# A change to a kernel

A Trainium2 kernel in raw Bass. Each change is traced through the code before it is run; then its result is given, and at the end why.

## The inputs

From the reference program:

~~~python
kernel_name = 'mk_adaln_ffn_d2_seqx_r4_3d198b'
~~~

The reference program's inputs, by name, type and shape:

~~~text
x: float32 [32, 64, 1024]
cond_128: float32 [32, 128]
fside_S_0: float32 [64]
L0_cond_W0: float32 [128, 128]
L0_cond_b0: float32 [128]
L0_cond_W1: float32 [128, 128]
L0_cond_b1: float32 [128]
L0_cond_W2: float32 [128, 8]
L0_cond_b2: float32 [8]
L0_cond_weight: float32 [8, 64, 64, 1]
L0_cond_bias_k: float32 [8, 64]
L0_ffn_weight: float32 [1024, 1024]
L0_ffn_bias: float32 [1024]
L0_ffn_gate_w: float32 [8, 1024]
L0_ffn_in_channel_scale: float32 [8, 1024]
L0_ffn_out_channel_scale: float32 [8, 1024]
L1_cond_weight: float32 [64, 16, 9]
L1_cond_c_weight: float32 [64, 128]
L1_ffn_W: float32 [1024, 1024]
L1_ffn_b: float32 [1024]
L1_ffn_Wq: float32 [256, 1024]
L1_ffn_Wk: float32 [256, 1024]
L1_ffn_A: float32 [8, 16, 1024]
L1_ffn_Bm: float32 [8, 1024, 16]
~~~

## The kernel

This version passes the check below. Parts that the changes do not touch are left out, as marked.

~~~python
from contextlib import ExitStack
import concourse.bass as bass
from concourse import mybir
F32 = mybir.dt.float32
F32R = mybir.dt.float32r
ALU = mybir.AluOpType
ACT = mybir.ActivationFunctionType
AX = mybir.AxisListType
P = 128
B, S, H = 32, 64, 1024
TILES = B * S // P
PAIRS = TILES // 2
L8 = H // P
HALF = 512
E = 8
K8 = 8
R = 16
DK = 32
GROUPS, CG, TAPS = 4, 16, 9
NBG = 2 * GROUPS
NB = P + 1
NQK = 2 * E * DK
NA = E * R
NH = (NQK + NA) // 2
NW = 2 * NH + HALF
C_W0, C_W1, C_W2 = 0, 128, 256
C_CW, C_CT, C_B0, C_B1 = 264, 328, 360, 361
C_GATE, C_ID = 362, 426
# ... lines 29 to 38 stand in the diff
    aggb_row = rows_dram[0:1].rearrange("a b s -> a (b s)")
    ctx_row = rows_dram[1:2].rearrange("a b s -> a (b s)")
    ctx = ExitStack()
    with ctx:
        def sb(name, shape, dt=F32):
            return ctx.enter_context(nc.sbuf_tensor(name, shape, dt))
        def sem(name):
            return ctx.enter_context(nc.semaphore(name))
        def sems(name):
            return [sem(f"{name}{p}") for p in range(2)]
        cst = sb("cst", [P, C_END])
        rws = sb("rws", [64, R_END])
        late = sb("late", [P, 2 * L8 * HALF], F32R)
        early = sb("early", [P, 2, L8, NW], F32R)
        lora = sb("lora", [P, 2, H], F32R)
        band = sb("band", [P, 2 * GROUPS, P])
        late_raw = sb("late_raw", [P, 2, H])
        stage = sb("stage", [P, 2, NW])
        scale_w = sb("scale_w", [64, H], F32R)
# ... lines 58 to 64 stand in the diff
        routing_t = sb("routing_t", [64, P], F32R)
        gate = sb("gate", [P, 64])
        qk = sb("qk", [P, 2, NQK // 2])
        wh = sb("wh", [P, NA])
        wh_t = sb("wh_t", [P, 2, P], F32R)
# ... lines 70 to 88 stand in the diff
        consts_loaded = sem("consts_loaded")
        rows_loaded = sem("rows_loaded")
        mix_loaded = sem("mix_loaded")
        scales_loaded = sem("scales_loaded")
        bias0_loaded = sem("bias0_loaded")
        bias1_loaded = sem("bias1_loaded")
        x_loaded = sems("x_loaded")
        aggb_loaded = sems("aggb_loaded")
        ctx_loaded = sems("ctx_loaded")
        stage_loaded = sems("stage_loaded")
        stage_hi = sems("stage_hi")
        stage_lo = sems("stage_lo")
        rows_stored = sem("rows_stored")
        mlp_done = sem("mlp_done")
        mlp_act = sem("mlp_act")
        ctx_done = sem("ctx_done")
        att_step = sem("att_step")
        att_exp = sem("att_exp")
        att_turned = sem("att_turned")
# ... lines 108 to 121 stand in the diff
        y_done = sem("y_done")
        y_biased = sem("y_biased")
        logits_done = sem("logits_done")
        gate_max = sem("gate_max")
        gate_exp = sem("gate_exp")
        gate_rcp = sem("gate_rcp")
        gate_prob = sem("gate_prob")
        routing_zeroed = sem("routing_zeroed")
# ... lines 130 to 144 left out
        pads_zeroed = sem("pads_zeroed")
# ... lines 146 to 163 left out
        band_loaded = sem("band_loaded")
        late_loaded = [sem(f"late_loaded{k}") for k in range(4)]
# ... lines 166 to 172 left out
        def tile_rows(dram, t):
            return dram[bass.ds(t * P, P), :]
        @block.sync
        def _(sp):
            def load_x(i, p):
                sp.dma_start(xs[:, p, :], tile_rows(x, 2 * i + p)).then_inc(x_loaded[p], 16)
            def load_row(row, i, p, loaded):
                src = row[0:1, bass.ds((2 * i + p) * P, P)]
                sp.dma_start(row_bc[:, p, :], src.broadcast_to([P, P])).then_inc(loaded[p], 16)
            def load_stage(p, src, n):
# ... lines 183 to 208 stand in the diff
            def load_next(i, p, both):
                sp.wait_ge(xb_ready, both)
# ... lines 211 to 224 stand in the diff
            last = PAIRS - 1
            for p in range(2):
                sp.wait_ge(y_biased, 4 * last + 2 * p + 2)
                load_row(ctx_row, 0, p, ctx_loaded)
            def load_raw(i, p):
                sp.wait_ge(x1_stored[p], 16 * (i + 1))
                src = tile_rows(x1_dram, 2 * i + p).rearrange("(n c) (l q) -> l c n q", c=CG, l=L8)
                half = L8 // 2
                for lo in range(2):
                    for l in range(half):
                        part = (lo * half + l) * CG
                        at = 1 - lo
                        sp.dma_start(raw[part:part + CG, p, :, at:at + P],
                                     src[(1 - lo) * half + l]).then_inc(raw_loaded[p], 16)
            sp.wait_ge(pads_zeroed, 2)
            load_raw(0, 0)
            load_raw(0, 1)
            sp.wait_ge(xb_ready, 2 * TILES)
            sp.dma_start(bias_bc[:, :], bias1.broadcast_to([P, H])).then_inc(bias1_loaded, 16)
            sp.dma_start(xs[:, 0, :], late_pairs[3]).then_inc(late_loaded[3], 16)
            store_x1(last, 0, 4 * last + 2)
            store_x1(last, 1, 4 * last + 4)
            def load_resid(i, p):
                sp.dma_start(resid[:, p, :], tile_rows(x1_dram, 2 * i + p)).then_inc(resid_loaded[p], 16)
# ... lines 249 to 251 left out
            def store_out(i, p, both):
                sp.wait_ge(out_ready, both)
                sp.dma_start(tile_rows(out, 2 * i + p), resid[:, p, :]).then_inc(out_stored[p], 16)
            with sp.Fori(0, PAIRS - 1) as i:
                for p in range(2):
# ... lines 257 to 259 left out
                    load_row(ctx_row, i + 1, p, ctx_loaded)
# ... lines 261 to 263 left out
            store_out(last, 0, 4 * last + 2)
            for h in range(2):
                sp.wait_ge(out_ready, 4 * last + 3 + h)
                cols = slice(h * HALF, (h + 1) * HALF)
                sp.dma_start(tile_rows(out, TILES - 1)[:, cols], resid[:, 1, cols]).then_inc(out_stored[1], 16)
# ... lines 269 to 271 left out
        def _(pe):
            mm = nc.tensor.matmul
            pe.wait_ge(consts_loaded, 16)
            mm(bank[0][:, 0:B], cst[:, C_W0:C_W0 + P], cst[:, C_CT:C_CT + B], start=True, stop=True).then_inc(mlp_done, 1)
            mm(bank[1][0:B, 0:S], cst[:, C_CT:C_CT + B], cst[:, C_CW:C_CW + S], start=True, stop=True).then_inc(ctx_done, 1)
            pe.wait_ge(mlp_act, 1)
# ... lines 278 to 304 stand in the diff
                    if c % 4 == 0:
                        pe.wait_ge(y_biased, 4 * i + 2 * p + 1 + c // 4)
                    last = mm(bank[2][:, 0:E], y_t[:, c, :], cst[:, C_GATE + c * E:C_GATE + (c + 1) * E],
                              start=(c == 0), stop=(c == L8 - 1))
                last.then_inc(logits_done, 1)
            def turn_routing(i, p):
                pe.wait_ge(routing_ready, 2 * i + p + 1)
                nc.tensor.transpose(bank[3][:, 0:P], routing[:, :, :, :].bitcast(F32).rearrange("p a b e -> p (a b e)"),
                                    ident).then_inc(routing_turned, 1)
            def product_in_scale(i, p):
                pe.wait_ge(routing_copied, 2 * i + p + 1)
                for h in range(2):
                    for c in range(4):
                        at = (4 * h + c) * P
                        last = mm(bank[2 + h][:, c * P:(c + 1) * P], scale_w[0:32, at:at + P], routing_t[0:32, :],
                                  start=True, stop=True)
                    last.then_inc(in_scale_done, 1)
            def product_out_scale():
                for h in range(2):
                    mm(bank[6 + h][:, :], routing_t[32:64, :], scale_w[32:64, h * HALF:(h + 1) * HALF],
                       start=True, stop=True).then_inc(out_scale_done, 1)
            def ffn0_step(i, p, k, first_tile=False):
                h, c, a = k // 16, k % 16 // 8 * 4 + k % 4, k % 8 // 4
                if k in (0, 8):
                    pe.wait_ge(u_hi, 4 * i + 2 * p + 1 + k // 8)
                if k in (4, 12):
                    pe.wait_ge(u_lo, 4 * i + 2 * p + 1 + k // 8)
# ... lines 332 to 343 stand in the diff
            pe.wait_ge(scale_ready, 1)
            pe.wait_ge(routing_zeroed, 1)
            turn_routing(0, 0)
            product_in_scale(0, 0)
            def period0(i, p, ni, q, first_tile=False):
                if not first_tile:
                    pe.wait_ge(y_biased, 4 * i + 2 * p + 2)
                    product_y(ni, q)
                for k in range(32):
                    if k == LOGITS_AT:
                        pe.wait_ge(u_ready, 4 * i + 2 * p + 2)
                        product_logits(ni, q)
                    if k == TURN_AT:
                        turn_routing(ni, q)
                    if k == SCALES_AT:
                        pe.wait_ge(out_scale_ready, 4 * i + 2 * p + 2)
                        product_in_scale(ni, q)
                        product_out_scale()
                    if k == LOGITS_AT // 2 and first_tile:
                        pe.wait_ge(y_biased, 4)
                        product_out_scale()
                    ffn0_step(i, p, k, first_tile)
            period0(0, 0, 0, 1, True)
            period0(0, 1, 1, 0)
            with pe.Fori(1, PAIRS - 1) as i:
                period0(i, 0, i, 1)
                period0(i, 1, i + 1, 0)
            last_i = PAIRS - 1
            period0(last_i, 0, last_i, 1)
            def product_conv(i, p):
                pe.wait_ge(raw_loaded[p], (i + 1) * (16 * L8))
                for n in range(NBG):
                    for s in range(2):
                        last = mm(bank[n // 4][:, (n % 4) * P:(n % 4 + 1) * P], raw[:, p, n, s:s + P],
                                  band[:, s * GROUPS + n % 4, :], start=(s == 0), stop=(s == 1))
                    if n % 4 == 3:
                        last.then_inc(conv_done, 1)
            for k in range(32):
                if k == CONV0_AT:
                    pe.wait_ge(y_biased, 2 * TILES)
                    pe.wait_ge(band_loaded, 16)
                    pe.wait_ge(pads_zeroed, 2)
                    product_conv(0, 0)
                ffn0_step(last_i, 1, k)
            def z_step(dst, w, p, k, close=True):
                c, (a, b) = k // 3, PRODUCTS[k % 3]
                return mm(dst, parts[:, p, a, c, :], w(b, c), start=(k == 0), stop=(close and k == 23))
            def period1(i, p, ni, q, late_ready=None):
                pe.wait_ge(z_hi, 4 * i + 2 * p + 2)
                pe.wait_ge(z_lo, 4 * i + 2 * p + 2)
                for h in range(2):
                    for k in range(24):
                        last = z_step(bank[2 + h][:, 0:NH], lambda b, c: early[:, b, c, h * NH:(h + 1) * NH], p, k)
                    last.then_inc(qk_done, 1)
                if ni is not None:
                    product_conv(ni, q)
                if late_ready:
                    pe.wait_ge(scaled, 2 * TILES)
                    pe.wait_ge(out_scale_ready, 2 * TILES)
                o = [bank[4 + 2 * p], bank[5 + 2 * p]]
                for k in range(24):
                    z_step(o[0][:, :], lambda b, c: early[:, b, c, 2 * NH:NW], p, k, False)
                pe.wait_ge(wh_ready, 2 * i + p + 1)
                nc.tensor.transpose(bank[3][:, NH:NH + P], wh[:, :], ident).then_inc(wh_turned, 1)
# ... lines 408 to 410 left out
                def add_lora(h):
                    for k, (a, b) in enumerate(PRODUCTS):
                        last = mm(o[h][:, :], wh_t[:, a, :], lora[:, b, h * HALF:(h + 1) * HALF],
                                  start=False, stop=(k == 2))
                    last.then_inc(ffn1_done, 1)
                for k in range(24):
                    z_step(o[1][:, :], lambda b, c: wlate_s[:, b, c, :], p, k, False)
                    if k == LORA_AT:
                        pe.wait_ge(wh_hi, 2 * i + p + 1)
# ... lines 420 to 428 stand in the diff
            period1(0, 0, 0, 1, True)
            def gates(i, p):
                pe.wait_ge(qk_mult, 2 * i + p)
                pe.wait_ge(z_biased, 4 * i + 2 * p + 2)
            gates(0, 1)
            period1(0, 1, 1, 0)
# ... lines 435 to 439 left out
            gates(last_i, 0)
            pe.wait_ge(out_ready, 4 * last_i - 2)
            period1(last_i, 0, last_i, 1)
            gates(last_i, 1)
            pe.wait_ge(out_ready, 4 * last_i)
            period1(last_i, 1, None, None)
# ... lines 446 to 480 stand in the diff
            def copy_routing(i, p):
                act.wait_ge(routing_turned, 2 * i + p + 1)
                do(routing_t[:, :], bank[3][0:64, 0:P], ACT.Copy).then_inc(routing_copied, 1)
            def round_parts(i, p, ready, done, cols, halves=(0, 1)):
                for h in halves:
                    act.wait_ge(ready, 4 * i + 2 * p + h + 1)
                    do(cols(parts[:, p, 0], h), cols(y_t, h), ACT.Copy).then_inc(done, 1)
            by_block = lambda a, h: a[:, 4 * h:4 * h + 4, :]
            by_token = lambda a, h: a[:, :, 64 * h:64 * h + 64]
            def copy_out_scale(i, p, reused):
                for h in range(2):
                    act.wait_ge(out_scale_done, 4 * i + 2 * p + h + 1)
                    if reused:
                        act.wait_ge(x1_ready, 4 * i + 2 * p - 1 + h)
                    do(os_sb[:, h * HALF:(h + 1) * HALF], bank[6 + h][:, :], ACT.Copy).then_inc(out_scale_ready, 1)
            def round_stage(p, n, loaded, dst):
                act.wait_ge(stage_loaded[p], loaded)
# ... lines 498 to 516 stand in the diff
            for k in range(4):
                act.wait_ge(late_loaded[k], 16)
                do(wlate_s[:, 0, 2 * k:2 * k + 2, :].rearrange("p c n -> p (c n)"), late_src[k],
                   ACT.Copy).then_inc(late_hi, 1)
            def period1(i, p, ni, q):
                nq, n0 = NQK // 2, NH - NQK // 2
                act.wait_ge(qk_done, 4 * i + 2 * p + 1)
                do(qk[:, 0, 0:n0], bank[2][:, nq:NH], ACT.Copy).then_inc(k_copied, 1)
                act.wait_ge(qk_done, 4 * i + 2 * p + 2)
                do(qk[:, 0, n0:nq], bank[3][:, 0:nq - n0], ACT.Copy).then_inc(k_copied, 1)
                act.wait_ge(score_max, 4 * i + 2 * p + 2)
                do(gate[:, 16:24], gate[:, 24:32], ACT.Exp, bias=gate[:, 2:3], scale=float(DK) ** -0.5,
                   accum_out=gate[:, 3:4]).then_inc(score_exp, 1)
                if ni is not None:
                    round_parts(ni, q, z_biased, z_hi, by_token, (0,))
                act.wait_ge(wh_turned, 2 * i + p + 1)
                do(wh_t[:, 0, :], bank[3][:, NH:NH + P], ACT.Copy).then_inc(wh_hi, 1)
                if ni is not None:
                    round_parts(ni, q, z_biased, z_hi, by_token, (1,))
            with act.Fori(0, PAIRS - 1) as i:
                period1(i, 0, i, 1)
                period1(i, 1, i + 1, 0)
            last = PAIRS - 1
            period1(last, 0, last, 1)
            period1(last, 1, None, None)
# ... lines 542 to 557 stand in the diff
            v.tensor_reduce(att[:, 8:9], att[:, 0:K8], AX.X, ALU.max, negate=True).then_inc(att_step, 1)
            dve.wait_ge(att_exp, 1)
            v.reciprocal(att[:, 10:11], att[:, 9:10]).then_inc(att_step, 1)
# ... lines 561 to 597 stand in the diff
                    dve.wait_ge(y_done, 4 * i + 2 * p + h + 1)
                    v.tensor_tensor(y_t[:, 4 * h:4 * h + 4, :], bank[b0 + h][:, :].rearrange("p (c t) -> p c t", c=4),
                                    row_bc[:, p:p + 1, :].broadcast_to([P, 4, P]), ALU.add).then_inc(y_biased, 1)
            def route(i, p):
                t1 = 2 * i + p + 1
                dve.wait_ge(logits_done, t1)
                v.tensor_reduce(gate[:, 0:1], bank[2][:, 0:E], AX.X, ALU.max, negate=True).then_inc(gate_max, 1)
# ... lines 605 to 608 left out
                v.tensor_scalar(gate[:, 32:40], gate[:, 8:16], gate[:, 4:5], None, ALU.mult).then_inc(gate_prob, 1)
                dve.wait_ge(gate_prob, t1)
                prob = gate[:, 32:40].rearrange("p (a b e) -> p a b e", a=1, b=1).broadcast_to([P, 2, 2, E])
                v.tensor_copy(routing[:, 0:2, 0:2, :], prob).then_inc(routing_hi, 1)
                dve.wait_ge(routing_hi, t1)
                v.tensor_tensor(routing[:, 0:2, 2:4, :], prob, routing[:, 0:2, 0:2, :].bitcast(F32),
                                ALU.subtract).then_inc(routing_ready, 1)
            def scale_in(i, p):
                for h in range(2):
                    dve.wait_ge(in_scale_done, 4 * i + 2 * p + h + 1)
                    y_h = y_t[:, 4 * h:4 * h + 4, :]
                    v.tensor_tensor(y_h, bank[2 + h][:, :].rearrange("p (c t) -> p c t", c=4), y_h,
                                    ALU.mult).then_inc(u_ready, 1)
            def take_rest(i, p, rounded, done, cols, halves=(0, 1)):
                for h in halves:
                    dve.wait_ge(rounded, 4 * i + 2 * p + h + 1)
                    v.tensor_tensor(cols(parts[:, p, 1], h), cols(y_t, h), cols(parts[:, p, 0], h).bitcast(F32),
                                    ALU.subtract).then_inc(done, 1)
            def scale_out(i, p, h):
                dve.wait_ge(ffn0_done, 4 * i + 2 * p + h + 1)
                dve.wait_ge(out_scale_ready, 4 * i + 2 * p + h + 1)
                o = os_sb[:, h * HALF:(h + 1) * HALF]
# ... lines 631 to 657 stand in the diff
                for h in halves:
                    dve.wait_ge(conv_done, 4 * i + 2 * p + h + 1)
                    zt = y_t[:, :, 64 * h:64 * h + 64].rearrange("p l (n c) -> p n l c", c=CG)
                    add = row_bc[:, p:p + 1, 64 * h:64 * h + 64].rearrange("p l (n c) -> p n l c", c=CG)
                    v.tensor_tensor(zt, bank[h][:, :].rearrange("p (n l c) -> p n l c", n=4, l=L8),
                                    add.broadcast_to([P, 4, L8, CG]), ALU.add).then_inc(z_biased, 1)
            dve.wait_ge(u_lo, 2 * TILES)
            add_context(0, 0)
            take_rest(0, 0, z_hi, z_lo, by_token)
            scale_out(last, 1, 0)
            scale_out(last, 1, 1)
            def rest_of_late(k):
                dve.wait_ge(late_hi, k + 1)
                cols = slice(2 * k, 2 * k + 2)
                hi, lo = (wlate_s[:, a, cols, :].rearrange("p c n -> p (c n)") for a in range(2))
                v.tensor_tensor(lo, late_src[k], hi.bitcast(F32), ALU.subtract).then_inc(late_lo, 1)
            rest_of_late(1)
            rest_of_late(3)
            def period1(i, p, ni, q):
                t1 = 2 * i + p + 1
                dve.wait_ge(k_copied, 2 * t1)
                v.tensor_tensor(qk[:, 1, :], bank[2][:, 0:NQK // 2], qk[:, 0, :], ALU.mult).then_inc(qk_mult, 1)
                dve.wait_ge(qk_mult, t1)
                v.tensor_reduce(gate[:, 24:32], qk[:, 1, :].rearrange("p (e d) -> p e d", e=E), AX.X,
                                ALU.add).then_inc(scores_ready, 1)
                dve.wait_ge(scores_ready, t1)
                v.tensor_reduce(gate[:, 5:6], gate[:, 24:32], AX.X, ALU.max, negate=True).then_inc(score_max, 1)
                dve.wait_ge(score_max, 2 * t1 - 1)
                v.tensor_scalar(gate[:, 2:3], gate[:, 5:6], float(DK) ** -0.5, None, ALU.mult).then_inc(score_max, 1)
# ... lines 687 to 689 left out
                w = gate[:, 16:24].rearrange("p (e a) -> p e a", a=1).broadcast_to([P, E, R])
                v.scalar_tensor_tensor(wh[:, :].rearrange("p (e r) -> p e r", e=E), w, gate[:, 6:7],
                                       bank[3][:, NH - NA:NH].rearrange("p (e r) -> p e r", e=E),
                                       ALU.mult, ALU.mult).then_inc(wh_ready, 1)
                if ni is not None:
                    add_context(ni, q, (0,))
                dve.wait_ge(wh_hi, t1)
                v.tensor_tensor(wh_t[:, 1, :], bank[3][:, NH:NH + P], wh_t[:, 0, :].bitcast(F32),
                                ALU.subtract).then_inc(wh_lo, 1)
                if ni is not None:
                    take_rest(ni, q, z_hi, z_lo, by_token, (0,))
                    add_context(ni, q, (1,))
                    take_rest(ni, q, z_hi, z_lo, by_token, (1,))
                dve.wait_ge(resid_ready, t1)
                for h in range(2):
                    dve.wait_ge(ffn1_done, 4 * i + 2 * p + h + 1)
                    o = resid[:, p, h * HALF:(h + 1) * HALF]
                    v.tensor_tensor(o, bank[4 + 2 * p + h][:, :], o, ALU.add).then_inc(out_ready, 1)
            with dve.Fori(0, PAIRS - 1) as i:
                period1(i, 0, i, 1)
                period1(i, 1, i + 1, 0)
            period1(last, 0, last, 1)
            period1(last, 1, None, None)
# ... lines 713 to 719 stand in the diff
                    pool.wait_ge(x1_stored[p], 16 * i)
                g.tensor_tensor(resid[:, p, :], xs[:, p, :], bias_bc[:, :], ALU.add).then_inc(xb_ready, 2)
            def make_x1(i, p):
                pool.wait_ge(xb_ready, 4 * i + 2 * p + 2)
                for h in range(2):
                    pool.wait_ge(scaled, 4 * i + 2 * p + h + 1)
                    cols = slice(h * HALF, (h + 1) * HALF)
                    g.tensor_tensor(resid[:, p, cols], os_sb[:, cols], resid[:, p, cols], ALU.add).then_inc(x1_ready, 1)
# ... lines 728 to 748 stand in the diff
                hi, lo = (wlate_s[:, a, 2 * k:2 * k + 2, :].rearrange("p c n -> p (c n)") for a in range(2))
                g.tensor_tensor(lo, late_src[k], hi.bitcast(F32), ALU.subtract).then_inc(late_lo, 1)
            pool.wait_ge(bias1_loaded, 16)
            def add_bias1(i, p):
                pool.wait_ge(resid_loaded[p], 16 * (i + 1))
                g.tensor_tensor(resid[:, p, :], resid[:, p, :], bias_bc[:, :], ALU.add).then_inc(resid_ready, 1)
# ... lines 755 to 757 left out
            add_bias1(last, 0)
            add_bias1(last, 1)
_INS = ["x", "consts", "rows", "mix", "wsign", "scales", "bias0", "toep", "wearly", "wlate", "bm", "bias1"]
def lay_out(a):
    import numpy as np
    f = {k: np.asarray(v) for k, v in a.items()}
    z = lambda *s: np.zeros(s, np.float32)
    perm = lambda w, axis: np.moveaxis(np.moveaxis(w, axis, -1).reshape(*np.moveaxis(w, axis, -1).shape[:-1], P, L8)
                                       .swapaxes(-1, -2).reshape(np.moveaxis(w, axis, -1).shape), -1, axis)
    turned = lambda w: w.reshape(w.shape[0], P, L8).transpose(1, 2, 0)
# ... lines 768 to 770 left out
    consts[:, C_W2:C_W2 + K8] = f["L0_cond_W2"]
    consts[:, C_CW:C_CW + S] = f["L1_cond_c_weight"].T
    consts[:, C_CT:C_CT + B] = f["cond_128"].T
    consts[:, C_B0] = f["L0_cond_b0"]
    consts[:, C_B1] = f["L0_cond_b1"]
    consts[:, C_GATE:C_GATE + L8 * E] = turned(f["L0_ffn_gate_w"]).reshape(P, L8 * E)
    consts[:, C_ID:C_ID + P] = np.eye(P, dtype=np.float32)
    rows = z(64, R_END)
    rows[0:B, R_B2:R_B2 + K8] = f["L0_cond_b2"]
    rows[0:B, R_FS:R_FS + S] = f["fside_S_0"]
    rows[0:K8, R_BK:R_BK + S] = f["L0_cond_bias_k"]
# ... lines 782 to 788 stand in the diff
    cw = f["L1_cond_weight"].reshape(GROUPS, CG, CG, TAPS)
    toep = z(2, L8, CG, GROUPS, L8, CG)
    for l in range(L8):
        for k in range(TAPS):
            m = l + k
            toep[m // L8, m % L8, :, :, l, :] = cw[:, :, :, k].transpose(2, 0, 1)
    toep = toep.transpose(1, 2, 0, 3, 4, 5).reshape(P, 2 * GROUPS * P)
    w1 = turned(perm(f["L1_ffn_W"], 0))
    wearly = np.concatenate([turned(f["L1_ffn_Wq"]), turned(f["L1_ffn_Wk"]),
                             turned(f["L1_ffn_A"].reshape(NA, H)), w1[:, :, 0:HALF]], axis=2)
    bm = perm(f["L1_ffn_Bm"], 1).transpose(0, 2, 1).reshape(NA, H)
    return dict(x=perm(f["x"], 2).reshape(TILES * P, H), consts=consts, rows=rows, mix=mix, wsign=wsign,
                scales=scales, bias0=perm(f["L0_ffn_bias"], 0)[None], toep=toep, wearly=wearly,
                wlate=w1[:, :, HALF:], bm=bm, bias1=perm(f["L1_ffn_b"], 0)[None])
def kernel(**inputs):
    import numpy as np
# ... lines 805 to 809 left out
    for name in _INS:
        a = np.ascontiguousarray(given[name])
        arrays[f"in_{name}"] = a
        args.append(nc.dram_tensor(f"in_{name}", a.shape, mybir.dt.from_np(a.dtype), kind="ExternalInput").ap())
    out = nc.dram_tensor("out_tokens", (TILES * P, H), F32, kind="ExternalOutput").ap()
# ... lines 815 to 817 left out
    return got.reshape(B, S, L8, P).swapaxes(2, 3).reshape(B, S, H)
~~~

## The check

Each version is built for the chip and then run in the instruction-level simulator with its race detector on. The run must end, and the outputs must be finite and agree with the reference within bounds. A version can fail by a data race, a semaphore race, a deadlock, NaN or inf, wrong values, a read of memory that it has not written, or a refusal by the build. The simulator fills memory that was never written with NaN and refuses most reads of bytes that still belong to an earlier tile.

## Change 1, to the kernel above

~~~diff
--- before.py
+++ after.py
@@ -29,10 +29,10 @@
 C_END = 554
 PRODUCTS = ((0, 0), (0, 1), (1, 0))
 LOGITS_AT, TURN_AT, SCALES_AT, CONV0_AT = 12, 20, 24, 8
+SIGNS_FIRST = 6
 LORA_AT = 11
-MIX_AT = (0, 5 * S, 17 * S, 33 * S, 49 * S, 64 * S, 65 * S)
 R_B2, R_FS, R_BK, R_LO, R_SG = 0, 8, 72, 136, 137
-R_END = 138
+R_HALF, R_TILE, R_END = 138, 266, 394
 def adaln_ffn_kernel(nc, x, consts, rows, mix, wsign, scales, bias0, toep, wearly, wlate, bm, bias1, out):
     x1_dram = nc.dram_tensor("x1_scratch", (TILES * P, H), F32, kind="Internal").ap()
     rows_dram = nc.dram_tensor("token_rows_scratch", (2, B, S), F32, kind="Internal").ap()
@@ -58,7 +58,11 @@
         parts = sb("parts", [P, 2, 2, L8, P], F32R)
         work = sb("work", [P, 4, H])
         xs = sb("xs", [P, 2, H])
-        shared = sb("shared", [P, 2 * NBG * NB])
+        raw = sb("raw", [P, 2, NBG, NB])
+        mix_w = sb("mix_w", [P, S, K8])
+        weighted = sb("weighted", [P, S, K8])
+        agg = sb("agg", [P, 2, P])
+        att_bc = sb("att_bc", [P, TILES, K8])
         bias_bc = sb("bias_bc", [P, H])
         row_bc = sb("row_bc", [P, 2, P])
         routing = sb("routing", [P, 4, 4, E], F32R)
@@ -70,19 +74,16 @@
         hid = sb("hid", [P, 2, B])
         att = sb("att", [B, 64])
         att_t = sb("att_t", [K8, B])
-        att_st = sb("att_st", [4 * K8, B], F32R)
-        att_parts = sb("att_parts", [B, 2, 2, K8], F32R)
         tok_rows = sb("tok_rows", [B, 2, S])
         signs = late[:, :].rearrange("p (c n) -> p c n", c=L8)
         wlate_s = late[:, :].rearrange("p (a c n) -> p a c n", a=2, c=L8)
         y_t = work[:, 0, :].rearrange("p (c t) -> p c t", c=L8)
         os_sb = work[:, 1, :]
         resid = work[:, 2:4, :]
-        mix_raw = work[0:4 * K8, :, :].rearrange("k a n -> k (a n)")
-        mix_st = early[0:4 * K8, 0, :, :].rearrange("k a n -> k (a n)")
-        agg = shared[:, 0:B * S]
-        agg_bo = agg.rearrange("p (b o) -> p b o", b=B)
-        raw = shared[:, :].rearrange("p (a n r) -> p a n r", a=2, n=NBG)
+        sign_src = [stage[:, 0, 0:H], stage[:, 1, 0:H], late_raw[:, 0, :], late_raw[:, 1, :], os_sb,
+                    band[:, :, :].rearrange("p a n -> p (a n)"), resid[:, 0, :], resid[:, 1, :]]
+        att_tiles = wh[0:B, :].rearrange("b (t k) -> b t k", t=TILES)
+        att_rep = qk[0:K8, :, :].rearrange("k a n -> k (a n)").rearrange("k (b r) -> k b r", b=4)
         late_src = [late_raw[:, 0, :], late_raw[:, 1, :], stage[:, 1, 0:H], xs[:, 0, :]]
         ident = cst[:, C_ID:C_ID + P]
         bank = [ctx.enter_context(nc.psum_tensor(f"bank{k}", [P, HALF], F32)) for k in range(8)]
@@ -108,14 +109,16 @@
         att_t_ready = sem("att_t_ready")
         aggb_done = sem("aggb_done")
         tok_rows_ready = sem("tok_rows_ready")
-        att_hi = sem("att_hi")
-        att_split = sem("att_split")
-        att_st_turned = sem("att_st_turned")
-        att_st_ready = sem("att_st_ready")
-        mix_hi = sem("mix_hi")
-        mix_ready = sem("mix_ready")
+        att_rep_ready = sem("att_rep_ready")
+        att_tiled = sem("att_tiled")
+        att_spread = sem("att_spread")
+        att_bc_ready = sem("att_bc_ready")
+        first_rows_done = sem("first_rows_done")
+        first_rows_ready = sem("first_rows_ready")
+        sign_loaded = [sem(f"sign_loaded{c}") for c in range(L8)]
+        signs_ready = sem("signs_ready")
+        agg_weighted = sem("agg_weighted")
         agg_zeroed = sem("agg_zeroed")
-        agg_done = sem("agg_done")
         agg_ready = sem("agg_ready")
         scale_hi = sem("scale_hi")
         scale_ready = sem("scale_ready")
@@ -183,26 +186,26 @@
                 sp.dma_start(stage[:, p, 0:n], src).then_inc(stage_loaded[p], 16)
             sp.dma_start(cst[:, :], consts).then_inc(consts_loaded, 16)
             sp.dma_start(rws[:, :], rows).then_inc(rows_loaded, 16)
+            load_x(0, 0)
             sp.dma_start(bias_bc[0:64, :], scales).then_inc(scales_loaded, 16)
-            load_x(0, 0)
             load_x(0, 1)
-            for c in range(2):
-                load_stage(c, wsign[:, c, :], H)
+            for c in range(L8):
+                sp.dma_start(sign_src[c], wsign[:, c, :]).then_inc(sign_loaded[c], 16)
             sp.wait_ge(scale_ready, 1)
             sp.dma_start(bias_bc[:, :], bias0.broadcast_to([P, H])).then_inc(bias0_loaded, 16)
             sp.wait_ge(tok_rows_ready, 2)
             sp.dma_start(rows_dram.rearrange("a b s -> b a s"), tok_rows[:, :, :]).then_inc(rows_stored, 16)
+            late_pairs = wlate.rearrange("q (k c) n -> k q (c n)", c=2)
+            sp.wait_ge(signs_ready, 1)
+            load_stage(0, wearly[:, 0, :], NW)
+            sp.wait_ge(signs_ready, 2)
+            load_stage(1, bm, H)
+            for k in range(2):
+                sp.wait_ge(signs_ready, 3 + k)
+                sp.dma_start(late_raw[:, k, :], late_pairs[k]).then_inc(late_loaded[k], 16)
+            sp.wait_ge(signs_ready, 6)
+            sp.dma_start(band[:, :, :].rearrange("p a n -> p (a n)"), toep).then_inc(band_loaded, 16)
             sp.wait_ge(rows_stored, 16)
-            load_row(aggb_row, 0, 0, aggb_loaded)
-            load_row(aggb_row, 0, 1, aggb_loaded)
-            sp.wait_ge(stage_hi[0], 4)
-            load_stage(0, wearly[:, 0, :], NW)
-            sp.wait_ge(stage_hi[1], 4)
-            load_stage(1, bm, H)
-            sp.dma_start(band[:, :, :].rearrange("p a n -> p (a n)"), toep).then_inc(band_loaded, 16)
-            late_pairs = wlate.rearrange("q (k c) n -> k q (c n)", c=2)
-            for k in range(2):
-                sp.dma_start(late_raw[:, k, :], late_pairs[k]).then_inc(late_loaded[k], 16)
             def store_x1(i, p, both):
                 sp.wait_ge(x1_ready, both)
                 sp.dma_start(tile_rows(x1_dram, 2 * i + p), resid[:, p, :]).then_inc(x1_stored[p], 16)
@@ -211,14 +214,14 @@
                 sp.wait_ge(y_biased, both)
                 load_x(i + 1, p)
                 load_row(aggb_row, i + 1, p, aggb_loaded)
-            sp.wait_ge(stage_hi[1], 5)
+            sp.wait_ge(stage_hi[1], 1)
             sp.wait_ge(stage_lo[1], 1)
             sp.dma_start(stage[:, 1, 0:H], late_pairs[2]).then_inc(late_loaded[2], 16)
             with sp.Fori(0, PAIRS - 1) as i:
                 load_next(i, 0, 4 * i + 2)
                 store_x1(i, 0, 4 * i + 2)
                 load_next(i, 1, 4 * i + 4)
-                sp.wait_ge(stage_hi[0], i + 5)
+                sp.wait_ge(stage_hi[0], i + 1)
                 sp.wait_ge(stage_lo[0], i + 1)
                 load_stage(0, wearly[:, bass.ds(i + 1, 1), :].rearrange("p a n -> p (a n)"), NW)
                 store_x1(i, 1, 4 * i + 4)
@@ -278,27 +281,24 @@
             mm(bank[0][:, B:2 * B], cst[:, C_W1:C_W1 + P], hid[:, 0, :], start=True, stop=True).then_inc(mlp_done, 1)
             pe.wait_ge(mlp_act, 2)
             mm(bank[2][0:B, 0:K8], hid[:, 1, :], cst[:, C_W2:C_W2 + K8], start=True, stop=True).then_inc(mlp_done, 1)
-            pe.wait_ge(att_split, 1)
-            nc.tensor.transpose(bank[2][0:4 * K8, 0:B], att_parts[:, :, :, :].bitcast(F32).rearrange("b i j k -> b (i j k)"),
-                                ident[0:B, 0:B]).then_inc(att_st_turned, 1)
+            pe.wait_ge(att_tiled, 1)
+            mm(bank[2][:, 0:P], rws[0:B, R_HALF:R_HALF + P], wh[0:B, :], start=True, stop=True).then_inc(att_spread, 1)
             nc.tensor.transpose(bank[3][0:K8, 0:B], att[:, 32:32 + K8], ident[0:B, 0:B]).then_inc(att_turned, 1)
-            pe.wait_ge(att_st_ready, 1)
-            for o in range(S):
-                k, at = 4 + o // 16, (o % 16) * B
-                pe.wait_ge(mix_ready, next(n for n, end in enumerate(MIX_AT) if end >= (o + 2) * S))
-                last = mm(bank[k][:, at:at + B], mix_st[:, o * S:(o + 2) * S], att_st[:, :], start=True, stop=True)
-                if o % 16 == 15:
-                    last.then_inc(agg_done, 1)
-                if o == 15:
-                    pe.wait_ge(att_t_ready, 1)
-                    mm(bank[0][0:B, 0:S], att_t[:, :], rws[0:K8, R_BK:R_BK + S], start=True, stop=True).then_inc(aggb_done, 1)
+            bias_k = rws[0:K8, R_BK:R_BK + S]
+            pe.wait_ge(att_rep_ready, 1)
+            for b in range(4):
+                last = mm(bank[3][:, P + b * S:P + (b + 1) * S], att_rep[:, b, :], bias_k, start=True, stop=True)
+            last.then_inc(first_rows_done, 1)
+            pe.wait_ge(att_t_ready, 1)
+            mm(bank[3][0:B, 3 * P:3 * P + S], att_t[:, :], bias_k, start=True, stop=True).then_inc(aggb_done, 1)
             def product_y(i, p, b0=0):
                 pe.wait_ge(x_loaded[p], 16 * (i + 1))
+                pe.wait_ge(agg_ready, 4 * i + 2 * p + 2)
                 for h in range(2):
                     for c in range(4):
                         at = (4 * h + c) * P
                         last = mm(bank[b0 + h][:, c * P:(c + 1) * P], xs[:, p, at:at + P],
-                                  agg[:, bass.ds((2 * i + p) * P, P)], start=True, stop=True)
+                                  agg[:, p, :], start=True, stop=True)
                     last.then_inc(y_done, 1)
             def product_logits(i, p):
                 for c in range(L8):
@@ -332,12 +332,11 @@
                 if k % 16 == 0 and not first_tile:
                     pe.wait_ge(scaled, 4 * i + 2 * p - 1 + h)
                 if first_tile and h == 0 and a == 0:
-                    pe.wait_ge(stage_hi[c % 2], c // 2 + 1)
+                    pe.wait_ge(signs_ready, c + 1)
                 last = mm(bank[4 + h][:, :], parts[:, p, a, c, :], signs[:, c, h * HALF:(h + 1) * HALF],
                           start=(k % 16 == 0), stop=(k % 16 == 15))
                 if k % 16 == 15:
                     last.then_inc(ffn0_done, 1)
-            pe.wait_ge(agg_ready, 8)
             product_y(0, 0)
             product_y(0, 1, 6)
             product_logits(0, 0)
@@ -420,9 +419,9 @@
                         pe.wait_ge(wh_lo, 2 * i + p + 1)
                         add_lora(0)
                 add_lora(1)
-            pe.wait_ge(stage_hi[0], 12)
+            pe.wait_ge(stage_hi[0], 8)
             pe.wait_ge(stage_lo[0], 8)
-            pe.wait_ge(stage_hi[1], 5)
+            pe.wait_ge(stage_hi[1], 1)
             pe.wait_ge(stage_lo[1], 1)
             pe.wait_ge(z_biased, 2)
             pe.wait_ge(u_ready, 2 * TILES)
@@ -446,35 +445,27 @@
         @block.scalar
         def _(act):
             do = nc.scalar.activation
-            act.dma_start(mix_raw, mix).then_inc(mix_loaded, 16)
-            def round_mix(k):
-                n = MIX_AT[k + 1] - MIX_AT[k]
-                src = MIX_AT[k] % (S * S)
-                do(mix_st[:, MIX_AT[k]:MIX_AT[k] + n], mix_raw[:, src:src + n], ACT.Copy,
-                   scale=rws[0:4 * K8, R_SG:R_SG + 1]).then_inc(mix_hi, 1)
+            act.dma_start(mix_w[:, :, :], mix).then_inc(mix_loaded, 16)
             for k in range(2):
                 act.wait_ge(mlp_done, k + 1)
                 do(hid[:, k, :], bank[0][:, k * B:(k + 1) * B], ACT.Gelu,
                    bias=cst[:, C_B0 + k:C_B0 + k + 1]).then_inc(mlp_act, 1)
-                if k == 0:
-                    act.wait_ge(rows_loaded, 16)
-                    act.wait_ge(mix_loaded, 16)
-                    round_mix(0)
             act.wait_ge(att_step, 2)
             do(att[:, 16:16 + K8], att[:, 0:K8], ACT.Exp, bias=att[:, 8:9], accum_out=att[:, 9:10]).then_inc(att_exp, 1)
-            for k in range(1, len(MIX_AT) - 1):
-                round_mix(k)
+            act.wait_ge(att_turned, 1)
+            do(att_rep[:, :, :], bank[3][0:K8, 0:4].rearrange("k (b a) -> k b a", a=1).broadcast_to([K8, 4, P]),
+               ACT.Copy).then_inc(att_rep_ready, 1)
+            do(att_t[:, :], bank[3][0:K8, 0:B], ACT.Copy).then_inc(att_t_ready, 1)
+            act.wait_ge(first_rows_done, 1)
+            do(row_bc[:, :, :].rearrange("p a n -> p (a n)"), bank[3][:, P:3 * P], ACT.Copy).then_inc(first_rows_ready, 1)
+            act.wait_ge(rows_loaded, 16)
             act.wait_ge(scales_loaded, 16)
             do(scale_w[:, :], bias_bc[0:64, :], ACT.Copy, scale=rws[:, R_SG:R_SG + 1]).then_inc(scale_hi, 1)
-            def sign_chunk(c):
-                p = c % 2
-                act.wait_ge(stage_loaded[p], 16 * (c // 2 + 1))
-                do(signs[:, c, :], stage[:, p, 0:H], ACT.Sign).then_inc(stage_hi[p], 1)
-                if c + 2 < L8:
-                    act.wait_ge(stage_hi[p], c // 2 + 1)
-                    act.dma_start(stage[:, p, 0:H], wsign[:, c + 2, :]).then_inc(stage_loaded[p], 16)
-            for c in range(L8):
-                sign_chunk(c)
+            def take_signs(c):
+                act.wait_ge(sign_loaded[c], 16)
+                do(signs[:, c, :], sign_src[c], ACT.Sign).then_inc(signs_ready, 1)
+            for c in range(SIGNS_FIRST):
+                take_signs(c)
             def gate_exps(i, p):
                 act.wait_ge(gate_max, 2 * i + p + 1)
                 do(gate[:, 8:16], bank[2][:, 0:E], ACT.Exp, bias=gate[:, 0:1], accum_out=gate[:, 1:2]).then_inc(gate_exp, 1)
@@ -498,19 +489,25 @@
                 do(dst, stage[:, p, 0:n], ACT.Copy).then_inc(stage_hi[p], 1)
             def tile0(i, p, reused=True, fresh=False):
                 gate_exps(i, p)
+                if not reused:
+                    take_signs(SIGNS_FIRST)
                 copy_routing(i, p)
+                if not reused:
+                    for c in range(SIGNS_FIRST + 1, L8):
+                        take_signs(c)
+                    act.wait_ge(signs_ready, L8)
                 if not fresh:
                     act.wait_ge(ffn0_done, 4 * i + 2 * p - 2)
                 round_parts(i, p, u_ready, u_hi, by_block)
                 copy_out_scale(i, p, reused)
             tile0(0, 0, False, True)
-            round_stage(1, H, 16 * 5, lora[:, 0, :])
+            round_stage(1, H, 16, lora[:, 0, :])
             tile0(0, 1, True, True)
             with act.Fori(0, PAIRS - 1) as i:
-                round_stage(0, NW, (i + 5) * 16, early[:, 0, bass.ds(i, 1), :].rearrange("p a n -> p (a n)"))
+                round_stage(0, NW, (i + 1) * 16, early[:, 0, bass.ds(i, 1), :].rearrange("p a n -> p (a n)"))
                 tile0(i + 1, 0)
                 tile0(i + 1, 1)
-            round_stage(0, NW, 16 * 12, early[:, 0, L8 - 1, :])
+            round_stage(0, NW, 16 * L8, early[:, 0, L8 - 1, :])
             act.wait_ge(ffn0_done, 2 * TILES - 2)
             round_parts(0, 0, z_biased, z_hi, by_token)
             act.wait_ge(ffn0_done, 2 * TILES)
@@ -542,16 +539,13 @@
         @block.vector
         def _(dve):
             v = nc.vector
+            v.memset(raw[0:64, :, :, 0:1], 0.0).then_inc(pads_zeroed, 1)
+            v.memset(raw[64:128, :, :, P:NB], 0.0).then_inc(pads_zeroed, 1)
+            v.memset(agg[:, :, :], 0.0).then_inc(agg_zeroed, 1)
+            v.memset(routing[:, 2:4, :, :].bitcast(F32), 0.0).then_inc(routing_zeroed, 1)
             dve.wait_ge(rows_loaded, 16)
             dve.wait_ge(ctx_done, 1)
             v.tensor_tensor(tok_rows[:, 1, :], bank[1][0:B, 0:S], rws[0:B, R_FS:R_FS + S], ALU.add).then_inc(tok_rows_ready, 1)
-            def rest_of_mix(k):
-                dve.wait_ge(mix_hi, k + 1)
-                n = MIX_AT[k + 1] - MIX_AT[k]
-                dst, src = MIX_AT[k], MIX_AT[k] % (S * S)
-                v.scalar_tensor_tensor(mix_st[:, dst:dst + n], mix_raw[:, src:src + n], rws[0:4 * K8, R_LO:R_LO + 1],
-                                       mix_st[:, dst:dst + n].bitcast(F32), ALU.mult, ALU.add).then_inc(mix_ready, 1)
-            rest_of_mix(0)
             dve.wait_ge(mlp_done, 3)
             v.tensor_tensor(att[:, 0:K8], bank[2][0:B, 0:K8], rws[0:B, R_B2:R_B2 + K8], ALU.add).then_inc(att_step, 1)
             dve.wait_ge(att_step, 1)
@@ -561,37 +555,35 @@
             dve.wait_ge(att_step, 3)
             v.tensor_scalar(att[:, 32:32 + K8], att[:, 16:16 + K8], att[:, 10:11], None, ALU.mult).then_inc(att_step, 1)
             dve.wait_ge(att_step, 4)
-            prob = att[:, 32:32 + K8].rearrange("p (a b e) -> p a b e", a=1, b=1).broadcast_to([B, 1, 2, K8])
-            v.tensor_copy(att_parts[:, 0:1, :, :], prob).then_inc(att_hi, 1)
-            dve.wait_ge(att_hi, 1)
-            v.tensor_tensor(att_parts[:, 1:2, :, :], prob, att_parts[:, 0:1, :, :].bitcast(F32), ALU.subtract).then_inc(att_split, 1)
-            dve.wait_ge(att_st_turned, 1)
-            v.tensor_copy(att_st[:, :], bank[2][0:4 * K8, 0:B]).then_inc(att_st_ready, 1)
-            rest_of_mix(1)
-            dve.wait_ge(att_turned, 1)
-            v.tensor_copy(att_t[:, :], bank[3][0:K8, 0:B]).then_inc(att_t_ready, 1)
-            rest_of_mix(2)
+            v.tensor_tensor(att_tiles, att[:, 32:32 + K8].rearrange("b (t k) -> b t k", t=1).broadcast_to([B, TILES, K8]),
+                            rws[0:B, R_TILE:R_TILE + P].rearrange("b (t k) -> b t k", t=TILES), ALU.mult).then_inc(att_tiled, 1)
+            dve.wait_ge(att_spread, 1)
+            v.tensor_copy(att_bc[:, :, :].rearrange("p t k -> p (t k)"), bank[2][:, 0:P]).then_inc(att_bc_ready, 1)
+            def mix_kernels(i, p, first_tile=False):
+                t = 2 * i + p
+                if not first_tile:
+                    dve.wait_ge(agg_ready, 2 * t)
+                v.tensor_tensor(weighted[:, :, :], mix_w[:, :, :], att_bc[:, bass.ds(t, 1), :].broadcast_to([P, S, K8]),
+                                ALU.mult).then_inc(agg_weighted, 1)
+                dve.wait_ge(agg_weighted, t + 1)
+                for h in range(2):
+                    rows = slice(h * S, (h + 1) * S)
+                    v.tensor_reduce(agg[rows, p, rows], weighted[rows, :, :], AX.X, ALU.add).then_inc(agg_ready, 1)
+            dve.wait_ge(mix_loaded, 16)
+            dve.wait_ge(att_bc_ready, 1)
+            dve.wait_ge(agg_zeroed, 1)
+            mix_kernels(0, 0, True)
+            mix_kernels(0, 1)
             dve.wait_ge(aggb_done, 1)
-            v.tensor_copy(tok_rows[:, 0, :], bank[0][0:B, 0:S]).then_inc(tok_rows_ready, 1)
-            for k in range(3, len(MIX_AT) - 1):
-                rest_of_mix(k)
+            v.tensor_copy(tok_rows[:, 0, :], bank[3][0:B, 3 * P:3 * P + S]).then_inc(tok_rows_ready, 1)
             dve.wait_ge(scale_hi, 1)
             v.scalar_tensor_tensor(scale_w[:, :], bias_bc[0:64, :], rws[:, R_LO:R_LO + 1], scale_w[:, :].bitcast(F32),
                                    ALU.mult, ALU.add).then_inc(scale_ready, 1)
-            v.memset(routing[:, 2:4, :, :].bitcast(F32), 0.0).then_inc(routing_zeroed, 1)
-            dve.wait_ge(agg_zeroed, 1)
-            for k in range(4):
-                dve.wait_ge(agg_done, k + 1)
-                src = bank[4 + k][0:64, :].rearrange("p (o b) -> p b o", b=B)
-                v.tensor_copy(agg_bo[0:64, 0::2, 16 * k:16 * k + 16], src[:, 0::2, :]).then_inc(agg_ready, 1)
-                src = bank[4 + k][64:128, :].rearrange("p (o b) -> p b o", b=B)
-                n = 16 if k < 3 else 15
-                ins = v.tensor_copy(agg_bo[64:128, 1::2, 16 * k + 1:16 * k + 1 + n], src[:, 1::2, 0:n])
-                if k == 3:
-                    ins = v.tensor_copy(agg_bo[64:128, 1::2, 0:1], src[:, 1::2, 15:16])
-                ins.then_inc(agg_ready, 1)
-            def add_mix_bias(i, p, first_tile=False, b0=0):
-                dve.wait_ge(aggb_loaded[p], 16 * (i + 1))
+            def add_mix_bias(i, p, first_tile=False, b0=0, first_rows=False):
+                if first_rows:
+                    dve.wait_ge(first_rows_ready, 1)
+                else:
+                    dve.wait_ge(aggb_loaded[p], 16 * i)
                 if not first_tile:
                     dve.wait_ge(u_lo, 4 * i + 2 * p)
                 for h in range(2):
@@ -631,27 +623,26 @@
                 v.tensor_tensor(o, bank[4 + h][:, :], o, ALU.mult).then_inc(scaled, 1)
             by_block = lambda a, h: a[:, 4 * h:4 * h + 4, :]
             by_token = lambda a, h: a[:, :, 64 * h:64 * h + 64]
-            def period0(i, p, ni, q, last_y=False, b0=0):
-                add_mix_bias(ni, q, b0=b0)
-                if last_y:
-                    v.memset(raw[0:64, :, :, 0:1], 0.0).then_inc(pads_zeroed, 1)
-                    v.memset(raw[64:128, :, :, P:NB], 0.0).then_inc(pads_zeroed, 1)
+            def period0(i, p, ni, q, mix_next=True, first=False):
+                add_mix_bias(ni, q, b0=6 if first else 0, first_rows=first)
+                if mix_next:
+                    mix_kernels(i + 1, p)
                 route(ni, q)
                 scale_out(i, p, 0)
                 scale_in(ni, q)
                 take_rest(ni, q, u_hi, u_lo, by_block)
                 scale_out(i, p, 1)
-            add_mix_bias(0, 0, True)
+            add_mix_bias(0, 0, True, first_rows=True)
             route(0, 0)
             scale_in(0, 0)
             take_rest(0, 0, u_hi, u_lo, by_block)
-            period0(0, 0, 0, 1, b0=6)
+            period0(0, 0, 0, 1, first=True)
             period0(0, 1, 1, 0)
             with dve.Fori(1, PAIRS - 1) as i:
                 period0(i, 0, i, 1)
                 period0(i, 1, i + 1, 0)
             last = PAIRS - 1
-            period0(last, 0, last, 1, True)
+            period0(last, 0, last, 1, False)
             def add_context(i, p, halves=(0, 1)):
                 dve.wait_ge(ctx_loaded[p], 16 * (i + 1))
                 dve.wait_ge(z_lo, 4 * i + 2 * p)
@@ -713,7 +704,6 @@
         @block.gpsimd
         def _(pool):
             g = nc.gpsimd
-            g.memset(agg, 0.0).then_inc(agg_zeroed, 1)
             def add_bias0(i, p, first_tiles=False):
                 pool.wait_ge(x_loaded[p], 16 * (i + 1))
                 if not first_tiles:
@@ -728,21 +718,21 @@
             def rest_of_stage(p, n, rounded, dst, hi):
                 pool.wait_ge(stage_hi[p], rounded)
                 g.tensor_tensor(dst, stage[:, p, 0:n], hi.bitcast(F32), ALU.subtract).then_inc(stage_lo[p], 1)
-            pool.wait_ge(agg_done, 4)
+            pool.wait_ge(signs_ready, L8)
             pool.wait_ge(bias0_loaded, 16)
             add_bias0(0, 0, True)
             add_bias0(0, 1, True)
-            rest_of_stage(1, H, 5, lora[:, 1, :], lora[:, 0, :])
+            rest_of_stage(1, H, 1, lora[:, 1, :], lora[:, 0, :])
             with pool.Fori(0, PAIRS - 1) as i:
                 make_x1(i, 0)
                 chunk = [early[:, a, bass.ds(i, 1), :].rearrange("p a n -> p (a n)") for a in range(2)]
-                rest_of_stage(0, NW, i + 5, chunk[1], chunk[0])
+                rest_of_stage(0, NW, i + 1, chunk[1], chunk[0])
                 add_bias0(i + 1, 0)
                 make_x1(i, 1)
                 add_bias0(i + 1, 1)
             last = PAIRS - 1
             make_x1(last, 0)
-            rest_of_stage(0, NW, 12, early[:, 1, L8 - 1, :], early[:, 0, L8 - 1, :])
+            rest_of_stage(0, NW, L8, early[:, 1, L8 - 1, :], early[:, 0, L8 - 1, :])
             make_x1(last, 1)
             for k in (0, 2):
                 pool.wait_ge(late_hi, k + 1)
@@ -782,7 +772,10 @@
     is_lo = (np.arange(64) // E) % 2
     rows[:, R_LO] = is_lo
     rows[:, R_SG] = 1 - 2 * is_lo
-    mix = np.tile(f["L0_cond_weight"].reshape(K8, S * S), (4, 1))
+    batch = np.arange(B)[:, None]
+    rows[0:B, R_HALF:R_HALF + P] = batch % 2 == np.arange(P)[None] // S
+    rows[0:B, R_TILE:R_TILE + P] = batch // 2 == np.arange(P)[None] // K8
+    mix = np.tile(f["L0_cond_weight"].reshape(K8, S, S).transpose(2, 1, 0), (2, 1, 1))
     scales = np.concatenate([np.tile(perm(f["L0_ffn_in_channel_scale"], 1), (4, 1)),
                              np.tile(perm(f["L0_ffn_out_channel_scale"], 1), (4, 1))])
     wsign = turned(perm(f["L0_ffn_weight"], 0))
~~~

### Trace

1. Hunks in order.
- Constants: `MIX_AT` goes, `R_HALF`, `R_TILE` and `SIGNS_FIRST` come.
- Buffers: `shared`, `att_st` and `att_parts` go. `raw`, `mix_w`, `weighted`, `agg` [P,2,P] and `att_bc` come. `sign_src` lays eight landing areas over stage, late_raw, os_sb, band and resid. `att_tiles` lies on wh, `att_rep` on qk.
- Semaphores: the mix and split set is replaced.
- SP: eight sign loads, then reloads gated by `signs_ready`; stage counts fall by 4.
- PE: spread into bank 2, transpose plus first rows plus aggb in bank 3, `product_y` waits on `agg_ready`.
- ACT: att_rep and att_t copies, row_bc copy, `take_signs`.
- DVE: early memsets, `mix_kernels`, `add_mix_bias` with first_rows.
- Pool: the agg memset goes, gate is `signs_ready` 8.
- Host: two mask blocks in rows, mix as [128,64,8].

2. Space. cst 2216, rws 1576, late 32768, early 73728, lora 8192, band 4096, late_raw 8192, stage 9216, scale_w 4096, parts 16384, work 16384, xs 8192, raw 8256, mix_w 2048, weighted 2048, agg 1024, att_bc 512, bias_bc 4096, row_bc 1024, routing 512, routing_t 512, gate 256, qk 2048, wh 512, wh_t 1024, hid 256, att 256, att_t 128, tok_rows 512. The sum is 210064 bytes. The Trainium skill's SBUF page leaves about 208 KiB, so about 2700 bytes remain.

3. Is the mixing arithmetic the same? The old product gave sum over k of W[k,o,m]·att[b,k] at agg[m,b,o]. The new mix is [m,o,k], tiled twice. att_bc[m,t,k] sums over b the mask b%2==m//64 times att[b,k] where b//2==t, so it is att[2t+m//64,k]. The reduce over k lands in agg[rows,p,rows], the same diagonal block. Off-diagonal blocks come from the memset, and `dve.wait_ge(agg_zeroed, 1)` orders it. Values agree.

4. mix_kernels counts. Tile 0 waits `agg_weighted` 1 and raises `agg_ready` to 2. Tile 1 waits `agg_ready` 2, then `agg_weighted` 2, ending at 4. Tile 2 (period0(0,0)) waits 4, tile 15 waits 30 and ends at 32. `product_y(i,p)` waits 2t+2: 2, 4, 32. Is agg[:,p] rewritten while PE reads it? mix_kernels(i+1,p) stands after DVE waited for y_done of (i,p) in an earlier add_mix_bias and of (ni,q) in this one, so the read has finished. The last period has mix_next False and there is no tile 16.

5. Row counts. Tiles (0,0) and (0,1) take `first_rows_ready`. Tile (i,p) with i≥1 waits 16·i, and load_next supplies one row for each p per trip i=0..6, reaching 112 = 16·7. The reload of row_bc stands behind y_biased, hence behind the ACT write. rows_dram is covered by `sp.wait_ge(rows_stored, 16)`.

6. Signs. `take_signs(c)` waits its own sign_loaded[c]. SP overwrites stage 0 at signs_ready 1, stage 1 at 2, late_raw at 3 and 4, band (c=5) at 6: each after its reader. os_sb (c=4) is first rewritten in copy_out_scale, behind ACT's wait for L8. resid is written by Pool after 8. On PE, k=0..3 wait for signs 1..4 and k=8..11 for 5..8. ACT does signs 6 and 7 in tile0(0,0), needing only gate_max and routing_turned, which PE gives before ffn0. No cycle.

7. Stage counts. stage_loaded[0] gets one load before the loop and seven in it, 8·16 at the end; ACT waits 16..112 in the loop, then 128. stage_hi[0] and stage_lo[0] reach 8, as PE demands. Stage 1: bm makes 16, hi 1 and lo 1, then late_pairs[2].

8. Start order. PE: spread after att_tiled, transpose, wait att_rep_ready, four products, wait att_t_ready, aggb. ACT: att_turned, att_rep, att_t, first_rows_done. DVE: att_spread, att_bc, mix kernels, aggb_done, tok_rows, scale_hi. Each wait has an earlier producer, so this prologue does not hang. wh and qk as scratch are finished long before period1. rws reads on PE follow DVE's rows_loaded wait through att_tiled.

9. Who touches bank 3 in that prologue, and when? ACT issues
`do(att_rep[:, :, :], bank[3][0:K8, 0:4]...).then_inc(att_rep_ready, 1)`
and then
`do(att_t[:, :], bank[3][0:K8, 0:B], ACT.Copy).then_inc(att_t_ready, 1)`.
PE has `pe.wait_ge(att_rep_ready, 1)` and then writes `bank[3][:, P + b * S:P + (b + 1) * S]`, columns 128 to 383 on all 128 partitions. `pe.wait_ge(att_t_ready, 1)` comes only after those four products. So at att_rep_ready = 1 ACT begins reading bank 3, partitions 0..7, columns 0..31, while PE writes bank 3 in the same quadrant 0. The bytes are disjoint. Does that save it? The Trainium skill's PSUM page says no: two engines on one bank and quadrant at once collide at disjoint columns too, and guarding must be by bank × quadrant.

10. A second pair in the same place. After att_t_ready PE writes `bank[3][0:B, 3 * P:3 * P + S]`, while ACT, released by first_rows_done, reads `bank[3][:, P:3 * P]` into row_bc. The aggb product has no wait for first_rows_ready. Then DVE, after aggb_done, reads bank 3 columns 384..447, also unordered with that ACT copy. The row_bc copy covers 256 columns and is still running when the small aggb product goes.

11. Are these closed by a later wait? turn_routing(0,0) writes bank 3 only after DVE passed first_rows_ready and tok_rows, so that one is ordered. Banks 0, 1, 6 and 7 for product_y have no ACT reader left; bank 2's att_bc read precedes product_logits. Nothing else covers steps 9 and 10.

12. Weighing. Arithmetic, counts, space and buffer reuse all hold. What stands is the sharing of bank 3 between PE, ACT and DVE without order, met first between the att_t copy and the first-rows products, and again at the aggb product. In the printed lines of other phases same-bank users are kept apart by waits. The forecast is a PSUM bank conflict; the doubt is whether the detector flags disjoint columns of one bank.

Verdict before the run: it fails with a data race (chance of passing: 27 in 100).

### Result

The version failed with a data race.

~~~text
PsumBankConflict: PSUM bank conflict (core 0): PE WRITE(bank3) and the earlier Activation READ(bank3) both use PSUM bank 3, partitions 0-31, and nothing orders them: the earlier instruction is Activation instruction #6 and engine PE is only synchronized with Activation instructions through #5.
Prior Instruction I-1668 : ACT Activation out=[dt.float32@att_t_set:[[32, 8], [1, 32]]] in=[dt.float32@bank3_set:[[512, 8], [1, 32]], 0, 1, 0] func=ActivationFunctionType.Copy  update:S[att_t_ready]++1
Current Instruction I-355 :  PE Matmult wait:S[att_rep_ready]>=1 out=[dt.float32@bank3_set+128:[[512, 128], [1, 64]]] in=[dt.float32@rws_set+72:[[394, 8], [1, 64]], dt.float32@qk_set:[[512, 8], [1, 128]]] start_tensor_calc=True stop_tensor_calc=True tile_size=(32, 128) tile_position=(0, 0) 
~~~

## Trying a fix

Step 9 found this. Activation #6 is the `att_t` copy, partitions 0-7, columns 0-31; the PE write at `bank3_set+128` waits only for `att_rep_ready`, hence synchronization through #5. Step 10's pair needs the same cure: `aggb` must follow `first_rows_ready`.

~~~diff
--- before.py
+++ after.py
@@ -287,8 +287,9 @@
             bias_k = rws[0:K8, R_BK:R_BK + S]
             pe.wait_ge(att_rep_ready, 1)
+            pe.wait_ge(att_t_ready, 1)
             for b in range(4):
                 last = mm(bank[3][:, P + b * S:P + (b + 1) * S], att_rep[:, b, :], bias_k, start=True, stop=True)
             last.then_inc(first_rows_done, 1)
-            pe.wait_ge(att_t_ready, 1)
+            pe.wait_ge(first_rows_ready, 1)
             mm(bank[3][0:B, 3 * P:3 * P + S], att_t[:, :], bias_k, start=True, stop=True).then_inc(aggb_done, 1)
             def product_y(i, p, b0=0):
~~~

PE now writes bank 3 only after both ACT copies out of the transpose, and writes the aggb product only after the `row_bc` copy. DVE's read through `aggb_done` therefore follows ACT too. ACT needs only `att_turned` and `first_rows_done`, both raised before the matching PE wait, so no cycle arises. Counts and space stay unchanged. The remaining risk is a second fault in the reused landing areas or in left-out lines, which this first message could hide. Chance of passing: 85 in 100.

The patched version passed the check.

The pass confirms that the two waits order both bank 3 pairs with no deadlock; the patched version was not run on a chip. The patch cures the fault. It gives up the possible overlap of the `att_t` copy with the four products, and of the `row_bc` copy with the aggb product. By the code, moving only the four products to an idle bank would keep both overlaps; that was not run. Neither wait was run alone, so the second is not proven by itself.

## Why change 1 failed

The deciding rule is the Trainium skill's PSUM rule: two engines must not use one bank and 32-partition quadrant together, even at disjoint columns. A chip would be harmed when the two overlap in time: the skill gives an error status, and wrong data for a colliding read.

The passing kernel had no such product in bank 3: its bias row went to `bank[0][0:B, 0:S]`.

The trace in hindsight. Step 9 decided it, with the right columns and partitions. The sums recount: 210064 bytes used, about 2700 left. Step 6 reads as if PE gave `gate_max` itself; DVE raises it, after PE's logits, and the order still holds. Step 10's phrase "is still running" is a timing guess that no run shows. The missing order it describes is real in the code: neither the aggb product nor the vector copy into `tok_rows` waits for `first_rows_ready`. The first run stopped at the first pair, so the second was never reported; the patched version orders both. The result settles step 12's doubt: the checker does flag disjoint columns of one bank. The pass supports the space, count and value checks in the simulator, since the patch changes only waits on PE.

To carry over. When a change packs several small products into one PSUM bank at different columns, list every access by another engine, read or write, to that bank in the same 32-partition quadrants, and check that a wait orders it before or after each new write. A semaphore from the first of two reads does not cover the second.
